# A change to a kernel

A Trainium2 kernel in raw Bass. Each change is traced through the code before it is run; then its result is given, and at the end why.

## The inputs

From the reference program:

~~~python
kernel_name = 'mk_decoder_postln_d1_seqx_r2_18be3a'
~~~

The reference program's inputs, by name, type and shape:

~~~text
x: float32 [16, 256, 2048]
ctx_4096: float32 [16, 256, 2048]
L0_ffn_W_base: float32 [2048, 2048]
L0_ffn_gate_W: float32 [8, 2048]
L0_ffn_A: float32 [8, 8, 2048]
L0_ffn_B: float32 [8, 2048, 8]
~~~

## The kernel

This version passes the check below. Parts that the changes do not touch are left out, as marked.

~~~python
from contextlib import ExitStack
import numpy as np
import concourse.bass as bass
from concourse import mybir
F32 = mybir.dt.float32
F16 = mybir.dt.float16
BF16 = mybir.dt.bfloat16
I32 = mybir.dt.int32
U32 = mybir.dt.uint32
ALU = mybir.AluOpType
ACT = mybir.ActivationFunctionType
AX = mybir.AxisListType
P = 128
L = 2048
C = 256
R = C // P
KT = L // P
BANK = 512
# ... lines 19 to 22 left out
AG = ER + EXPERTS
# ... lines 24 to 26 left out
HALF = L // 2
KC = 2
PREFETCHED = 3
def after(eng, sem, value):
    if isinstance(value, int) and value <= 0:
        return
    eng.wait_ge(sem, value)
class Chain:
    def __init__(self, nc, eng, sem, pad):
        self.eng, self.sem, self.base, self.count = eng, sem, 0, 0
        self.pad_memset, self.pad = nc.vector.memset, pad[:]
    def link(self, instruction):
        self.count += 1
        instruction.then_inc(self.sem, 1)
        self.eng.wait_ge(self.sem, self.base + self.count)
    def settle(self):
        self.pad_memset(self.pad, 0.0)
    def mark(self):
        done, self.count = self.count, 0
        self.base = self.base + done
        return done
def batch_slots(eng, chain, nb, slot, links):
    for n in (-2, -1, 0, 1):
        slot(n, n // 2, n % 2)
        if chain:
            chain.mark()
    if nb > 4:
        start = chain.base - 2 * links if chain else 0
        with eng.Fori(1, (nb - 2) // 2) as m:
            for parity in range(2):
                n = 2 * m + parity
                if chain:
                    chain.base, chain.count = n * links + start, 0
                slot(n, m, parity)
                if chain:
                    assert chain.count == links, (chain.count, links)
        if chain:
            chain.base, chain.count = start + (nb - 2) * links, 0
    for n in (nb - 2, nb - 1):
        slot(n, n // 2, n % 2)
        if chain:
            chain.mark()
# ... lines 69 to 84 left out
def chunk_rows(w_chunks, c):
    at = c * KC * BANK
    return w_chunks[at // L, :, at % L:at % L + KC * BANK]
def wait_stored(eng, stored, nb):
    for per_tile in stored:
        for sem in per_tile:
            eng.wait_ge(sem, 16 * (nb // 2))
def attention_pass(nc, src, ctx_in, x2_out, w_chunks, b_rows, ag_in, consts, stored, eps_column, tag):
    nb = src.shape[0] // C
    w_rows = w_chunks.rearrange("c p o -> (c p) o")
    PIECES = 2 * R
    with ExitStack() as st:
        def sb(name, shape, dt):
            return st.enter_context(nc.sbuf_tensor(f"{name}_{tag}", shape, dt))
        def sem(name):
# ... lines 100 to 109 stand in the diff
        u_t = sb("u_t", [P, HALF // P, C], BF16)
        power = sb("power", [P, 4, C], BF16)
        fwd = sb("fwd", [P, HALF // P, 2 * PAIRS], BF16)
        inv = sb("inv", [P, 4, BANK], BF16)
        junk, junk_w = sb("junk", [P, HALF], BF16), sb("junk_w", [P, HALF], BF16)
# ... lines 115 to 118 left out
        rs1, nb1 = sb("rs1", [P, R], F32), sb("nb1", [P, R], F32)
# ... lines 120 to 128 left out
        sumsq = [sb(f"sumsq{i}", [P, PIECES], F32) for i in range(2)]
        sumall = [sb(f"sumall{i}", [P, PIECES], F32) for i in range(2)]
        scale = [sb(f"scale{i}", [P, 1], F32) for i in range(2)]
        iscale = [sb(f"iscale{i}", [P, 1], F32) for i in range(2)]
        lscale = [sb(f"lscale{i}", [P, 1], F32) for i in range(2)]
        rowmax, nmax = sb("rowmax", [P, R], F32), sb("nmax", [P, R], F32)
# ... lines 135 to 151 stand in the diff
        vhi_done, vlo_done = sem("vhi_done"), sem("vlo_done")
        fwd_done, sq_done, inv_done = sem("fwd_done"), sem("sq_done"), sem("inv_done")
        g_free = [sem(f"g_free{r}") for r in range(R)]
# ... lines 155 to 177 stand in the diff
                        if isinstance(n, int) and n == 0:
                            sp.dma_start(w_tile[0:ER, :], b_rows).then_inc(w_loaded, 16)
                        else:
                            sp.dma_start(w_tile[:], w_rows[bass.ds((n - 1) * P, P), :]).then_inc(w_loaded, 16)
                def store(n, parity):
                    if is_batch(n, nb):
                        for r in range(R):
                            sp.wait_ge(x2_ready[r], n + 1)
                            sp.dma_start(x2_out[bass.ds(n * C + r * P, P), :], x2buf[parity][:, r]).then_inc(stored[parity][r], 16)
                def load_x(n, parity):
                    if is_batch(n, nb):
                        for r in range(R):
                            after(sp, ctx_added, CG * (n - 2) + NBANK * (r + 1))
# ... lines 191 to 203 stand in the diff
                batch_slots(sp, None, nb, slot, 0)
                sp.wait_ge(stored[0][0], 16)
# ... lines 206 to 210 left out
                store(nb - 1, (nb - 1) % 2)
                for r in range(R):
                    sp.wait_ge(stored[0][r], 16 * (nb // 2))
                sp.wait_ge(prefetched, 16 * (PREFETCHED + 2))
            @block.gpsimd
            def _(pool):
                g = nc.gpsimd
                chain = Chain(nc, pool, pool_step, consts["pad"])
                def settle():
                    g.tensor_tensor(pool_pad[:], columns[:, MINUS_ONE], columns[:, MINUS_ONE], ALU.mult)
                def norm_steps(i, mv, eps_at, rstd, nbias, ready):
                    g.tensor_tensor(var_eps[i][:], mv[:, :, 1], columns[:, eps_at], ALU.add)
                    chain.link(g.tensor_tensor(nmean[i][:], mv[:, :, 0], columns[:, MINUS_ONE], ALU.mult))
                    chain.link(g.tensor_tensor(rstd, var_eps[i][:], columns[:, MINUS_HALF], ALU.pow))
                    g.tensor_tensor(nbias, nmean[i][:], rstd, ALU.mult).then_inc(ready, 1)
                def slot(n, half, parity):
                    cur, nxt, n2 = is_batch(n, nb), is_batch(n + 1, nb), is_batch(n + 2, nb)
                    other = 1 - parity
                    def fold(r):
                        if n2:
# ... lines 231 to 254 stand in the diff
                        for r in range(R):
# ... lines 256 to 299 stand in the diff
                            at = slice(i * HALF, (i + 1) * HALF)
                            act.wait_ge(w_loaded, 16 * (n + 3))
                            after(act, w_squared, 2 * (n + 2) + i)
                            if isinstance(n, int) and n == -2:
                                act.wait_ge(w_cleared, 1)
                                nc.scalar.activation(junk_w[0:ER, :], w_tile[0:ER, at], ACT.Square,
                                                     accum_out=w_sumsq[0:ER, i:i + 1]).then_inc(w_squared, 1)
# ... lines 307 to 318 stand in the diff
                            nc.scalar.activation(x2buf[parity][:, 0], x2buf[parity][:, 0], ACT.Identity, bias=nb2[:, 0:1],
                                                 scale=rs2[:, 0:1]).then_inc(x2_ready[0], 1)
                    def softmax_exp(r):
                        if nxt:
                            after(act, p_ready, R * n + r + 1)
# ... lines 324 to 361 stand in the diff
                v = nc.vector
                chain = Chain(nc, dve, dve_step, consts["pad"])
                v.memset(w_sumsq[:], 0.0).then_inc(w_cleared, 1)
                def slot(n, half, parity):
                    cur, nxt, n2 = is_batch(n, nb), is_batch(n + 1, nb), is_batch(n + 2, nb)
                    other = 1 - parity
                    def x2_stats(j):
# ... lines 369 to 382 stand in the diff
                            chain.link(v.tensor_reduce(gmax[:, r:r + 1], ps_g[r][:, 1:BANK], AX.X, ALU.max, apply_absolute_value=True))
# ... lines 384 to 390 stand in the diff
                                after(dve, stored[parity][r], 16 * half)
                            dve.wait_ge(context_done, CG * n + j + 1)
# ... lines 393 to 407 stand in the diff
                        chain.settle()
                        v.bn_aggr(mv2[:, 1], stats2[:, 1].rearrange("p a b -> p (a b)")).then_inc(mv2_ready, 1)
                    def softmax_max(r):
                        if nxt:
                            dve.wait_ge(sim_done, R * (n + 1) + r + 1)
                            dve.wait_ge(scale_ready, n + 2)
                            chain.link(v.tensor_reduce(rowmax[:, r:r + 1], ps_s[r][:, 0:C], AX.X, ALU.max))
                            v.tensor_scalar(nmax[:, r:r + 1], rowmax[:, r:r + 1], iscale[other][:], -(C ** -0.5), ALU.mult,
                                            ALU.mult).then_inc(nmax_ready, 1)
                    def softmax_norm(r):
                        if nxt:
                            dve.wait_ge(exp_done, R * (n + 1) + r + 1)
                            chain.link(v.reciprocal(rinv[:, r:r + 1], psum_e[:, r:r + 1]))
                            chain.link(v.tensor_scalar(p_hi[:, r], expd[:, r], rinv[:, r:r + 1], None, ALU.mult))
                            v.scalar_tensor_tensor(p_lo[:, r], expd[:, r], rinv[:, r:r + 1], p_hi[:, r], ALU.mult,
                                                   ALU.subtract).then_inc(p_ready, 1)
                    def x_stats(r):
                        if n2:
                            dve.wait_ge(x_loaded[parity][r], 16 * (half + 2))
                            for b in range(NBANK):
                                ins = v.bn_stats(stats[:, r, b], xbuf[parity][:, r, b * BANK:(b + 1) * BANK])
                            chain.link(ins)
                            if r == 0:
                                after(dve, mv1_free, n + 2)
                            chain.settle()
                            ins = v.bn_aggr(mv1[:, r], stats[:, r].rearrange("p a b -> p (a b)"))
                            if r == 0:
# ... lines 435 to 460 stand in the diff
                        dve.wait_ge(w_reduced, 1)
                        scale_steps(nc, chain, consts["w_scale"][:], consts["w_iscale"][:], w_total_all[:], tmp[:, 0:1])
                batch_slots(dve, chain, nb, slot, 16)
            @block.tensor
            def _(pe):
# ... lines 466 to 485 stand in the diff
                                ins = nc.tensor.transpose(out[:, i * P:(i + 1) * P], u_rows[:, r, i * P:(i + 1) * P], ident16[:])
                        ins.then_inc(t_filled, 1)
# ... lines 488 to 526 stand in the diff
                            if m == 3:
                                pe.wait_ge(sq_done, 4 * (n + 1) + 1)
                            for k in range(HALF // P):
                                ins = nc.tensor.matmul(ps_t[m % 3][:, 0:C], fwd[:, k, m * P:(m + 1) * P], u_t[:, k, :],
                                                       start=(k == 0), stop=(k == HALF // P - 1))
                            ins.then_inc(fwd_done, 1)
                        logits(1)
                        pe.wait_ge(sq_done, 4 * (n + 2))
                        for r in range(R):
# ... lines 536 to 539 left out
                            for m in range(4):
                                ins = nc.tensor.matmul(ps_g[r][:], power[:, m, r * P:(r + 1) * P], inv[:, m, :],
                                                       start=(m == 0), stop=(m == 3))
                            ins.then_inc(inv_done, 1)
# ... lines 544 to 554 left out
def feed_forward(nc, x2, out, w_chunks, b_rows, consts, x2_stored):
    NT = x2.shape[0] // P
    CHUNKS = NBANK * KT // KC
    BUFFERS = PREFETCHED + 2
    with ExitStack() as st:
        def sb(name, shape, dt):
            return st.enter_context(nc.sbuf_tensor(f"{name}_f", shape, dt))
        def sem(name):
            return st.enter_context(nc.semaphore(f"{name}_f"))
# ... lines 564 to 570 left out
        ag_raw = consts["ag_raw"][:].rearrange("p (k c) -> p k c", k=KT)
        b_raw = y[0]
        chunk = [c[:] for c in consts["chunks"]]
        chunk += [y[1][:, i * KC * BANK:(i + 1) * KC * BANK].rearrange("p (k c) -> p k c", k=KC) for i in range(2)]
        ag_sumsq, ag_total = sb("ag_sumsq", [P, 2], F32), sb("ag_total", [P, 2], F32)
        ag_scale, ag_iscale = sb("ag_scale", [P, 2], F32), sb("ag_iscale", [P, 2], F32)
        stats, mv = sb("stats", [P, NBANK, 6], F32), sb("mv", [P, R, 2], F32)
# ... lines 578 to 584 stand in the diff
        top_f = sb("top_f", [P, 2], F32)
# ... lines 586 to 590 left out
        ident, ident16 = consts["ident"], consts["ident_bf16"]
        expert_ids, columns = consts["expert_ids"], consts["columns"]
        w_scale, w_iscale = consts["w_scale"], consts["w_iscale"]
        def pb(name, shape, dt):
            return st.enter_context(nc.psum_tensor(f"{name}_f", shape, dt))
        ps_y = [pb(f"ps_y{j}", [P, BANK], F32) for j in range(NBANK)]
        ps_a, ps_h = pb("ps_a", [P, BANK], F32), pb("ps_h", [P, 2, BANK], BF16)
        ps_t = [pb(f"ps_t{i}", [P, BANK], F32) for i in range(2)]
# ... lines 599 to 605 left out
        t_filled, hi_done, t_free = sem("t_filled"), sem("hi_done"), sem("t_free")
        a_done, a_read, nmax_ready, exp_done, h_ready = sem("a_done"), sem("a_read"), sem("nmax_ready"), sem("exp_done"), sem("h_ready")
# ... lines 608 to 634 left out
        with nc.Block() as block:
# ... lines 636 to 725 left out
            def _(dve):
# ... lines 727 to 732 left out
                def slot(t, half, parity):
                    cur, nxt = is_batch(t, NT), is_batch(t + 1, NT)
                    def bank_out(j):
# ... lines 736 to 738 left out
                        at = slice(j * BANK, (j + 1) * BANK)
                        v.scalar_tensor_tensor(y[parity][:, at], ps_y[j][:], w_iscale[:], xn[parity][:, at], ALU.mult,
                                               ALU.add).then_inc(evacuated, 1)
                    def low_half(q):
                        if nxt:
                            dve.wait_ge(hi_done, 4 * (t + 1) + q + 1)
                            v.tensor_tensor(x_lo[1 - parity][:, 4 * q:4 * q + 4, :], ps_t[q % 2][:].rearrange("p (k c) -> p k c", k=4),
                                            x_hi[1 - parity][:, 4 * q:4 * q + 4, :], ALU.subtract).then_inc(t_free, 1)
# ... lines 747 to 749 left out
                    if not cur:
# ... lines 751 to 755 left out
                        for i, cols in enumerate((slice(0, ER), slice(ER, AG))):
                            dve.wait_ge(ag_hi_done, i + 1)
                            v.scalar_tensor_tensor(ag_t[:, :, AG + cols.start:AG + cols.stop], ag_raw[:, :, cols], ag_scale[:, i:i + 1],
                                                   ag_t[:, :, cols], ALU.mult, ALU.subtract).then_inc(ag_split, 1)
# ... lines 760 to 762 left out
                        v.scalar_tensor_tensor(b_stack[ER:P, 1], b_raw[ER:P, :], w_scale[ER:P, :], b_stack[ER:P, 0], ALU.mult,
                                               ALU.subtract).then_inc(b_split, 1)
                        for c in range(4, 8):
# ... lines 766 to 773 stand in the diff
                    chain.link(v.tensor_reduce(tmp2[:], ag[:, ER:AG], AX.X, ALU.max))
                    v.tensor_scalar(nmax[:], tmp2[:], -1.0, None, ALU.mult).then_inc(nmax_ready, 1)
                    dve.wait_ge(exp_done, t + 1)
                    chain.settle()
                    chain.link(v.max(top[:], probs[:]))
                    chain.settle()
# ... lines 780 to 820 left out
            def _(pe):
                def slot(t, half, parity):
                    cur, nxt = is_batch(t, NT), is_batch(t + 1, NT)
                    other = 1 - parity
                    def transposed_bank(q):
                        if nxt:
                            if q == 0:
                                after(pe, x_loaded[other], 16 * (half + 1))
                            after(pe, t_free, 4 * (t + 1) + q - 1)
                            for i in range(4):
                                k = 4 * q + i
                                ins = nc.tensor.transpose(ps_t[q % 2][:, i * P:(i + 1) * P], xn[other][:, k * P:(k + 1) * P], ident[:])
                            ins.then_inc(t_filled, 1)
# ... lines 834 to 860 left out
                    for i in range(2):
                        ins = nc.tensor.transpose(ps_h[:, i, 0:P], h_parts[:, 2 * i:2 * i + 2].rearrange("p a b -> p (a b)"), ident16[:])
# ... lines 863 to 878 left out
def setup(nc, consts):
    with ExitStack() as st:
        ident_ready = st.enter_context(nc.semaphore("ident_ready"))
        with nc.Block() as block:
            @block.sync
            def _(sp):
                sp.dma_start(consts["ident"][:], consts["ident_dram"]).then_inc(ident_ready, 16)
                sp.dma_start(consts["expert_ids"][:], consts["expert_dram"]).then_inc(ident_ready, 16)
            @block.vector
            def _(dve):
# ... lines 889 to 894 stand in the diff
    nb = x.shape[0] // C
    TOP = 7
    BITS = L.bit_length() - 1
    with ExitStack() as st:
        def sb(name, shape, dt):
            return st.enter_context(nc.sbuf_tensor(f"{name}_c", shape, dt))
        def sem(name):
            return st.enter_context(nc.semaphore(f"{name}_c"))
        rows = sb("rows", [P, R, L], F32)
# ... lines 904 to 913 left out
        ident = consts["ident"]
        ps_t = [st.enter_context(nc.psum_tensor(f"ps_t{i}_c", [P, BANK], F32)) for i in range(2)]
        ps_f = [st.enter_context(nc.psum_tensor(f"ps_f{i}_c", [P, BANK], F32)) for i in range(2)]
        ps_c = [st.enter_context(nc.psum_tensor(f"ps_c{i}_c", [P, BANK], F32)) for i in range(2)]
# ... lines 918 to 920 left out
        t_filled, t_copied, fwd_done, squared = sem("t_filled"), sem("t_copied"), sem("fwd_done"), sem("squared")
# ... lines 922 to 1052 left out
def guard_flag(nc, consts, flag):
    with ExitStack() as st:
        bound, most, most_all = consts["g_lags"], consts["most"], consts["most_all"]
        reduced, step = [st.enter_context(nc.semaphore(x)) for x in ("reduced", "flag_step")]
        with nc.Block() as block:
# ... lines 1058 to 1062 left out
            def _(dve):
                nc.vector.scalar_tensor_tensor(bound[:], consts["g_energy"][:], L / 32.0, consts["g_lags"][:], ALU.mult,
                                               ALU.add).then_inc(step, 1)
# ... lines 1066 to 1070 left out
def x2_in_place(nc, stored, nb):
    with nc.Block() as block:
        @block.sync
        def _(sp):
            wait_stored(sp, stored, nb)
def decoder_layer(nc, x, ctx_in, w_chunks, ag_in, b_rows, fwd_dram, inv_dram, ident_dram, expert_dram, forward_dram,
                  inverse_dram, out):
    rows = x.shape[0]
    x2 = nc.dram_tensor("x2_scratch", (rows, L), F32, kind="Internal").ap()
    z = nc.dram_tensor("z_scratch", (rows, L), F32, kind="Internal").ap()
    with ExitStack() as st:
        def sb(name, shape, dt):
            return st.enter_context(nc.sbuf_tensor(name, shape, dt))
        def stored_sems(tag):
            return [[st.enter_context(nc.semaphore(f"stored{i}{r}_{tag}")) for r in range(R)] for i in range(2)]
# ... lines 1086 to 1091 stand in the diff
            chunks=[sb(f"chunk{c}", [P, KC, BANK], F32) for c in range(PREFETCHED)],
            most=sb("most", [P, 1], F32), most_all=sb("most_all", [P, 1], F32),
# ... lines 1094 to 1134 left out
~~~

## The check

Each version is built for the chip and then run in the instruction-level simulator with its race detector on. The run must end, and the outputs must be finite and agree with the reference within bounds. A version can fail by a data race, a semaphore race, a deadlock, NaN or inf, wrong values, a read of memory that it has not written, or a refusal by the build. The simulator fills memory that was never written with NaN and refuses most reads of bytes that still belong to an earlier tile.

## Change 1, to the kernel above

~~~diff
--- before.py
+++ after.py
@@ -100,10 +100,11 @@
             return st.enter_context(nc.semaphore(f"{name}_{tag}"))
         x2buf = [sb(f"x2buf{i}", [P, R, L], F32) for i in (1, 0)][::-1]
         xbuf = [sb(f"xbuf{i}", [P, R, L], F32) for i in range(2)]
-        cbuf = [sb(f"cbuf{i}", [P, R, L], F32) for i in range(2)]
-        v_hi, v_lo = sb("v_hi", [P, R, L], F16), sb("v_lo", [P, R, L], F16)
+        cbuf = sb("cbuf", [P, R, L], F32)
+        v_hi = [sb(f"v_hi{i}", [P, R, L], F16) for i in range(2)]
+        v_lo = [sb(f"v_lo{i}", [P, R, L], F16) for i in range(2)]
         q_hi, q_lo = sb("q_hi", [P, KT, C], F16), sb("q_lo", [P, KT, C], F16)
-        k_hi, k_lo = sb("k_hi", [P, KT, C], F16), sb("k_lo", [P, KT, C], F16)
+        k_both = sb("k_both", [P, KT, 2, C], F16)
         p_hi, p_lo = sb("p_hi", [P, R, C], F16), sb("p_lo", [P, R, C], F16)
         expd = sb("expd", [P, R, C], F32)
         u_rows = sb("u_rows", [P, R, HALF], BF16)
@@ -135,17 +136,18 @@
         psum_e, rinv = sb("psum_e", [P, R], F32), sb("rinv", [P, R], F32)
         gmax = sb("gmax", [P, R], F32)
         ident = consts["ident"]
-        ident16 = consts["ident_bf16"]
+        ident16, ident_f16 = consts["ident_bf16"], consts["ident_f16"]
         g_lags, g_energy, columns = consts["g_lags"], consts["g_energy"], consts["columns"]
         ps_t = [st.enter_context(nc.psum_tensor(f"ps_t{i}_{tag}", [P, BANK], F32)) for i in range(3)]
         ps_c = [st.enter_context(nc.psum_tensor(f"ps_c{i}_{tag}", [P, BANK], F32)) for i in range(2)]
         ps_s = [st.enter_context(nc.psum_tensor(f"ps_s{i}_{tag}", [P, BANK], F32)) for i in range(R)]
         ps_g = [st.enter_context(nc.psum_tensor(f"ps_g_{tag}", [P, BANK], F32)), ps_s[0]]
         x_loaded = [[sem(f"x_loaded{i}{r}") for r in range(R)] for i in range(2)]
-        c_loaded = [[sem(f"c_loaded{i}{r}") for r in range(R)] for i in range(2)]
+        c_loaded = [sem(f"c_loaded{r}") for r in range(R)]
         prefetched = sem("prefetched")
         tables_loaded = sem("tables_loaded")
-        folded, x1_ready, ln1_ready = sem("folded"), sem("x1_ready"), sem("ln1_ready")
+        folded, ln1_ready = sem("folded"), sem("ln1_ready")
+        x1_ready = [sem(f"x1_ready{r}") for r in range(R)]
         sumsq_done, sumall_done, scale_ready = sem("sumsq_done"), sem("sumall_done"), sem("scale_ready")
         t_filled, hi_done, t_free = sem("t_filled"), sem("hi_done"), sem("t_free")
         sim_done, nmax_ready, exp_done, p_ready = sem("sim_done"), sem("nmax_ready"), sem("exp_done"), sem("p_ready")
@@ -155,23 +157,40 @@
         context_done, ctx_added = sem("context_done"), sem("ctx_added")
         ln2_ready, x2_ready = sem("ln2_ready"), [sem(f"x2_ready{r}") for r in range(R)]
         dve_step, pool_step = sem("dve_step"), sem("pool_step")
-        u_copied, c_scaled = sem("u_copied"), sem("c_scaled")
+        evac_even, evac_odd = sem("evac_even"), sem("evac_odd")
         w_cleared = sem("w_cleared")
         w_loaded, w_squared, w_summed, w_reduced = sem("w_loaded"), sem("w_squared"), sem("w_summed"), sem("w_reduced")
         mv1_ready, mv2_ready, mv1_free = sem("mv1_ready"), sem("mv2_ready"), sem("mv1_free")
-        TB = 18
-        TS = 16
+        ORDER = "k0 k1 k2 q0 k3 q1 k4 q2 k5 q3 k6 q4 k7 q5 u0 q6 u1 q7".split()
+        SHORT = [name for name in ORDER if name[0] != "q"]
+        TQ, TB = KT // 4 * R, len(ORDER)
+        EVAC = len(SHORT) // 2
+        def bank_at(p):
+            kind, i = ORDER[p][0], int(ORDER[p][1])
+            return (kind, i, 0) if kind == "u" else (kind, i // 4, 4 * (i % 4))
+        def emptied(p):
+            if ORDER[p][0] == "q":
+                return t_free, TQ, int(ORDER[p][1]) + 1
+            e = SHORT.index(ORDER[p])
+            return (evac_even, evac_odd)[e % 2], EVAC, e // 2 + 1
         W_TILES = L // P + 1
         assert nb == L // P
         CG = R * NBANK
+        def bank_of_halves(p):
+            kind, r, kk = bank_at(p)
+            bank = ps_t[p % 3][:]
+            if kind == "k":
+                return (k_both[:, kk:kk + 4, :, r * P:(r + 1) * P],
+                        bank.bitcast(F16).rearrange("p (k h c) -> p k h c", k=4, h=2))
+            return u_t[:, :, r * P:(r + 1) * P], bank.bitcast(BF16).rearrange("p (k c) -> p k c", c=P)
         with nc.Block() as block:
             @block.sync
             def _(sp):
-                def load_context(n, parity):
+                def load_context(n):
                     if is_batch(n, nb):
-                        after(sp, vlo_done, PIECES * (n - 1))
                         for r in range(R):
-                            sp.dma_start(cbuf[parity][:, r], ctx_in[bass.ds(n * C + r * P, P), :]).then_inc(c_loaded[parity][r], 16)
+                            after(sp, vlo_done, R * (n - 1) + r + 1)
+                            sp.dma_start(cbuf[:, r], ctx_in[bass.ds(n * C + r * P, P), :]).then_inc(c_loaded[r], 16)
                 def load_weights(n):
                     if is_batch(n, W_TILES):
                         after(sp, w_squared, 2 * n)
@@ -191,13 +210,13 @@
                             sp.dma_start(xbuf[parity][:, r], src[bass.ds(n * C + r * P, P), :]).then_inc(x_loaded[parity][r], 16)
                 def slot(n, half, parity):
                     if isinstance(n, int) and n == -2:
+                        load_context(0)
                         load_x(0, 0)
-                        load_context(0, 0)
                         load_weights(0)
                         sp.dma_start(fwd[:], consts["fwd_dram"]).then_inc(tables_loaded, 16)
                         sp.dma_start(inv[:], consts["inv_dram"]).then_inc(tables_loaded, 16)
                     else:
-                        load_context(n + 2, parity)
+                        load_context(n + 2)
                         load_weights(n + 2)
                         store(n - 1, 1 - parity)
                         load_x(n + 2, parity)
@@ -231,24 +250,26 @@
                             pool.wait_ge(x_loaded[parity][r], 16 * (half + 2))
                             g.tensor_tensor(u_rows[:, r], xbuf[parity][:, r, 0:HALF], xbuf[parity][:, r, HALF:L],
                                             ALU.subtract).then_inc(folded, 1)
-                    def value_low(i):
-                        if nxt:
-                            r, at = i // 2, slice(i % 2 * HALF, (i % 2 + 1) * HALF)
-                            pool.wait_ge(vhi_done, R * (n + 1) + r + 1)
-                            g.tensor_tensor(v_lo[:, r, at], cbuf[other][:, r, at], v_hi[:, r, at], ALU.subtract).then_inc(vlo_done, 1)
+                    def scale_context(r):
+                        if n2:
+                            pool.wait_ge(vhi_done, R * (n + 2) + r + 1)
+                            settle()
+                            chain.link(g.tensor_scalar(cbuf[:, r], cbuf[:, r], scale[parity][:], 1.0, ALU.mult, ALU.mult))
+                    def value_low(r, i):
+                        if n2:
+                            at = slice(i * HALF, (i + 1) * HALF)
+                            ins = g.tensor_tensor(v_lo[parity][:, r, at], cbuf[:, r, at], v_hi[parity][:, r, at], ALU.subtract)
+                            if i == 1:
+                                ins.then_inc(vlo_done, 1)
                     def reduce_context():
                         if n2:
                             pool.wait_ge(sumsq_done, PIECES * (n + 3))
                             settle()
                             g.partition_all_reduce(sumall[parity][:], sumsq[parity][:], P,
                                                    bass.bass_isa.ReduceOp.add).then_inc(sumall_done, 1)
-                    first = isinstance(n, int) and n == -2
-                    if not first:
-                        reduce_context()
+                    reduce_context()
                     if n2:
                         after(pool, t_filled, TB * (n + 2))
-                    value_low(0)
-                    value_low(1)
                     fold(0)
                     if cur:
                         pool.wait_ge(mv2_ready, n + 1)
@@ -256,44 +277,45 @@
                             after(pool, x2_ready[r], n)
                         norm_steps(1, mv2, EPS_AT, rs2[:], nb2[:], ln2_ready)
                     fold(1)
-                    value_low(2)
+                    scale_context(0)
+                    value_low(0, 0)
                     if n2:
                         pool.wait_ge(mv1_ready, n + 3)
-                        after(pool, x1_ready, R * (n + 2))
+                        for r in range(R):
+                            after(pool, x1_ready[r], n + 2)
                         g.tensor_tensor(mean_sq[:], mv1[:, :, 0], mv1[:, :, 0], ALU.mult)
                         norm_steps(0, mv1, eps_column, rs1[:], nb1[:], ln1_ready)
                         pool.wait_ge(ln1_ready, n + 3)
                         g.tensor_tensor(g_energy[:, bass.ds((n + 2) * R, R)], mean_sq[:], mv1[:, :, 1], ALU.add).then_inc(mv1_free, 1)
-                    value_low(3)
-                    if first:
-                        reduce_context()
-                    if n2:
-                        pool.wait_ge(scale_ready, n + 3)
-                        settle()
-                        for r in range(R):
-                            g.tensor_scalar(cbuf[parity][:, r], cbuf[parity][:, r], scale[parity][:], 1.0, ALU.mult,
-                                            ALU.mult).then_inc(c_scaled, 1)
+                    value_low(0, 1)
+                    scale_context(1)
+                    value_low(1, 0)
+                    value_low(1, 1)
                     if isinstance(n, int) and n == nb - 1:
                         pool.wait_ge(w_summed, 1)
                         g.partition_all_reduce(w_total_all[:], w_total[:], P, bass.bass_isa.ReduceOp.add).then_inc(w_reduced, 1)
-                batch_slots(pool, chain, nb, slot, 4)
+                batch_slots(pool, chain, nb, slot, 6)
             @block.scalar
             def _(act):
                 def slot(n, half, parity):
                     cur, nxt, n2 = is_batch(n, nb), is_batch(n + 1, nb), is_batch(n + 2, nb)
                     other = 1 - parity
-                    def transposed_high(q):
-                        act.wait_ge(t_filled, TB * (n + 1) + q + 1)
-                        r, kk = (q // 4) % 2, 4 * (q % 4)
-                        bank = ps_t[q % 3][:].rearrange("p (k c) -> p k c", k=4)
-                        hi = q_hi if q < CG else k_hi
-                        nc.scalar.activation(hi[:, kk:kk + 4, r * P:(r + 1) * P], bank, ACT.Copy).then_inc(hi_done, 1)
+                    def emptied_bank(p):
+                        if nxt and (ORDER[p][0] == "q" or emptied(p)[0] is evac_even):
+                            act.wait_ge(t_filled, TB * (n + 1) + p + 1)
+                            kind, r, kk = bank_at(p)
+                            if kind == "q":
+                                bank = ps_t[p % 3][:].rearrange("p (k c) -> p k c", k=4)
+                                nc.scalar.activation(q_hi[:, kk:kk + 4, r * P:(r + 1) * P], bank, ACT.Copy).then_inc(hi_done, 1)
+                            else:
+                                dst, bank = bank_of_halves(p)
+                                nc.scalar.activation(dst, bank, ACT.Copy).then_inc(evac_even, 1)
                     def square_context(i):
                         if n2:
                             r, at = i // 2, i % 2 * HALF
-                            act.wait_ge(c_loaded[parity][r], 16 * (half + 2))
+                            act.wait_ge(c_loaded[r], 16 * (n + 3))
                             after(act, sumsq_done, PIECES * (n + 2) + i)
-                            nc.scalar.activation(junk[:], cbuf[parity][:, r, at:at + HALF], ACT.Square,
+                            nc.scalar.activation(junk[:], cbuf[:, r, at:at + HALF], ACT.Square,
                                                  accum_out=sumsq[parity][:, i:i + 1]).then_inc(sumsq_done, 1)
                     def square_weights(i):
                         if is_batch(n + 2, W_TILES):
@@ -307,12 +329,12 @@
                             else:
                                 nc.scalar.activation(junk_w[:], w_tile[:, at], ACT.Square,
                                                      accum_out=w_sumsq[:, bass.ds(2 * (n + 2) + i, 1)]).then_inc(w_squared, 1)
-                    def normalise1(r):
+                    def normalise1():
                         if n2:
                             act.wait_ge(ln1_ready, n + 3)
-                            act.wait_ge(folded, R * (n + 2) + r + 1)
-                            nc.scalar.activation(xbuf[parity][:, r], xbuf[parity][:, r], ACT.Identity, bias=nb1[:, r:r + 1],
-                                                 scale=rs1[:, r:r + 1]).then_inc(x1_ready, 1)
+                            act.wait_ge(folded, R * (n + 2) + 1)
+                            nc.scalar.activation(xbuf[parity][:, 0], xbuf[parity][:, 0], ACT.Identity, bias=nb1[:, 0:1],
+                                                 scale=rs1[:, 0:1]).then_inc(x1_ready[0], 1)
                     def normalise2():
                         if cur:
                             act.wait_ge(ln2_ready, n + 1)
@@ -324,38 +346,37 @@
                             act.wait_ge(nmax_ready, R * (n + 1) + r + 1)
                             nc.scalar.activation(expd[:, r], ps_s[r][:, 0:C], ACT.Exp, bias=nmax[:, r:r + 1],
                                                  scale=lscale[other][:], accum_out=psum_e[:, r:r + 1]).then_inc(exp_done, 1)
-                    first = isinstance(n, int) and n == -2
-                    if first:
-                        normalise1(0)
-                        normalise1(1)
                     for j in range(CG):
+                        emptied_bank(2 * j)
+                        emptied_bank(2 * j + 1)
+                        if 1 <= j <= PIECES:
+                            square_context(j - 1)
+                        if j >= 6 and not (isinstance(n, int) and n == -2):
+                            square_weights(j - 6)
+                    for p in range(2 * CG, TB):
+                        emptied_bank(p)
+                    def value_high(r):
+                        if n2:
+                            after(act, context_done, CG * (n + 1))
+                            act.wait_ge(scale_ready, n + 3)
+                            nc.scalar.activation(v_hi[parity][:, r], cbuf[:, r], ACT.Copy, scale=scale[parity][:]).then_inc(vhi_done, 1)
+                    def guard_squares(m):
                         if nxt:
-                            transposed_high(2 * j)
-                            transposed_high(2 * j + 1)
-                        if j in (0, 2, 4, 6):
-                            square_context(j // 2)
-                        elif j in (3, 5):
-                            square_weights(j // 2 - 1)
-                    if nxt:
-                        after(act, context_done, CG * (n + 1))
-                        nc.scalar.activation(v_hi[:, 0], cbuf[other][:, 0], ACT.Copy).then_inc(vhi_done, 1)
-                        for r in range(R):
-                            act.wait_ge(t_filled, TB * (n + 1) + TS + r + 1)
-                            bank = ps_t[(TS + r) % 3][:].bitcast(BF16).rearrange("p (k c) -> p k c", c=P)
-                            nc.scalar.activation(u_t[:, :, r * P:(r + 1) * P], bank, ACT.Copy).then_inc(u_copied, 1)
-                        nc.scalar.activation(v_hi[:, 1], cbuf[other][:, 1], ACT.Copy).then_inc(vhi_done, 1)
-                    if nxt:
-                        after(act, inv_done, R * (n + 1))
-                        for m in range(4):
+                            after(act, inv_done, R * (n + 1))
                             act.wait_ge(fwd_done, 4 * (n + 1) + m + 1)
                             nc.scalar.activation(power[:, m], ps_t[m % 3][:, 0:C], ACT.Square).then_inc(sq_done, 1)
+                    value_high(0)
+                    guard_squares(0)
+                    value_high(1)
+                    for m in range(1, 4):
+                        guard_squares(m)
                     softmax_exp(0)
                     normalise2()
-                    if not first:
-                        normalise1(0)
+                    if isinstance(n, int) and n == -2:
+                        square_weights(0)
+                        square_weights(1)
+                    normalise1()
                     softmax_exp(1)
-                    if not first:
-                        normalise1(1)
                 batch_slots(act, None, nb, slot, 0)
             @block.vector
             def _(dve):
@@ -369,14 +390,17 @@
                         dve.wait_ge(ctx_added, CG * n + j + 1)
                         r, b = j // NBANK, j % NBANK
                         return v.bn_stats(stats2[:, r, b], x2buf[parity][:, r, b * BANK:(b + 1) * BANK])
-                    def transposed_low(q):
-                        if nxt:
-                            r, kk = (q // 4) % 2, 4 * (q % 4)
+                    def emptied_bank(p):
+                        if nxt and ORDER[p][0] == "q":
+                            kind, r, kk = bank_at(p)
                             at = (slice(None), slice(kk, kk + 4), slice(r * P, (r + 1) * P))
-                            bank = ps_t[q % 3][:].rearrange("p (k c) -> p k c", k=4)
-                            hi, lo = (q_hi, q_lo) if q < CG else (k_hi, k_lo)
-                            after(dve, hi_done, TS * (n + 1) + q + 1)
-                            v.tensor_tensor(lo[at], bank, hi[at], ALU.subtract).then_inc(t_free, 1)
+                            bank = ps_t[p % 3][:].rearrange("p (k c) -> p k c", k=4)
+                            dve.wait_ge(hi_done, TQ * (n + 1) + int(ORDER[p][1]) + 1)
+                            v.tensor_tensor(q_lo[at], bank, q_hi[at], ALU.subtract).then_inc(t_free, 1)
+                        elif nxt and emptied(p)[0] is evac_odd:
+                            dve.wait_ge(t_filled, TB * (n + 1) + p + 1)
+                            dst, bank = bank_of_halves(p)
+                            v.tensor_copy(dst, bank).then_inc(evac_odd, 1)
                     def guard_lags(r):
                         if cur:
                             dve.wait_ge(inv_done, R * n + r + 1)
@@ -384,7 +408,8 @@
                             v.tensor_tensor(g_lags[:, bass.ds(n * R + r, 1)], gmax[:, r:r + 1], ps_g[r][:, 0:1],
                                             ALU.subtract).then_inc(g_free[r], 1)
                     for j in range(CG):
-                        transposed_low(2 * j)
+                        emptied_bank(2 * j)
+                        emptied_bank(2 * j + 1)
                         if cur:
                             r, b = j // NBANK, j % NBANK
                             if b == 0:
@@ -393,15 +418,14 @@
                             v.scalar_tensor_tensor(x2buf[parity][:, r, b * BANK:(b + 1) * BANK], ps_c[j % 2][:], iscale[parity][:],
                                                    xbuf[parity][:, r, b * BANK:(b + 1) * BANK], ALU.mult,
                                                    ALU.add).then_inc(ctx_added, 1)
-                            if j and not nxt:
+                            if j:
                                 x2_stats(j - 1)
-                        transposed_low(2 * j + 1)
-                        if j == 3:
+                        if j == 0:
                             guard_lags(1)
+                    for p in range(2 * CG, TB):
+                        emptied_bank(p)
                     if cur:
-                        for j in range(CG) if nxt else (CG - 1,):
-                            ins = x2_stats(j)
-                        chain.link(ins)
+                        chain.link(x2_stats(CG - 1))
                         after(dve, ln2_ready, n)
                         chain.settle()
                         chain.link(v.bn_aggr(mv2[:, 0], stats2[:, 0].rearrange("p a b -> p (a b)")))
@@ -435,26 +459,27 @@
                                 chain.link(ins)
                             else:
                                 ins.then_inc(mv1_ready, 1)
-                    softmax_max(0)
-                    x_stats(0)
-                    first = isinstance(n, int) and n == -2
-                    if first:
-                        x_stats(1)
                     if n2:
                         dve.wait_ge(sumall_done, n + 3)
                         chain.link(v.tensor_reduce(tmp[:, 0:1], sumall[parity][:], AX.X, ALU.add))
                         scale_steps(nc, chain, scale[parity][:], iscale[parity][:], tmp[:, 0:1], tmp2[:, 0:1])
                         v.tensor_scalar(lscale[parity][:], iscale[parity][:], C ** -0.5, None, ALU.mult).then_inc(scale_ready, 1)
-                    if not first:
-                        x_stats(1)
+                    x_stats(0)
+                    softmax_max(0)
+                    x_stats(1)
                     softmax_norm(0)
                     guard_lags(0)
-                    softmax_max(1)
-                    softmax_norm(1)
+                    if n2:
+                        dve.wait_ge(ln1_ready, n + 3)
+                        dve.wait_ge(folded, R * (n + 2) + 2)
+                        v.tensor_scalar(xbuf[parity][:, 1], xbuf[parity][:, 1], rs1[:, 1:2], nb1[:, 1:2], ALU.mult,
+                                        ALU.add).then_inc(x1_ready[1], 1)
                     if cur:
                         dve.wait_ge(ln2_ready, n + 1)
                         v.tensor_scalar(x2buf[parity][:, 1], x2buf[parity][:, 1], rs2[:, 1:2], nb2[:, 1:2], ALU.mult,
                                         ALU.add).then_inc(x2_ready[1], 1)
+                    softmax_max(1)
+                    softmax_norm(1)
                     if isinstance(n, int) and n == nb - 1:
                         dve.wait_ge(w_squared, W_TILES)
                         v.tensor_reduce(w_total[:], w_sumsq[:], AX.X, ALU.add).then_inc(w_summed, 1)
@@ -466,20 +491,28 @@
                 def slot(n, half, parity):
                     cur, nxt = is_batch(n, nb), is_batch(n + 1, nb)
                     other = 1 - parity
-                    def transposed_bank(q):
-                        after(pe, t_free, TS * (n + 1) + max(q - 2, 0))
-                        r, kk = (q // 4) % 2, 4 * (q % 4)
-                        bank = ps_t[q % 3]
-                        if q < CG and q % 4 == 0:
-                            pe.wait_ge(x1_ready, R * (n + 1) + r + 1)
-                        if CG <= q < 2 * CG and q % 4 == 0:
-                            pe.wait_ge(c_scaled, R * (n + 1) + r + 1)
-                        if q < 2 * CG:
-                            rows = xbuf[other] if q < CG else cbuf[other]
+                    def transposed_bank(p):
+                        if not nxt:
+                            return
+                        if p >= 3:
+                            emptied_by, counts, count = emptied(p - 3)
+                            pe.wait_ge(emptied_by, counts * (n + 1) + count)
+                        bank = ps_t[p % 3]
+                        kind, r, kk = bank_at(p)
+                        if kind == "q":
+                            if kk == 0:
+                                pe.wait_ge(x1_ready[r], n + 2)
                             for i in range(4):
-                                ins = nc.tensor.transpose(bank[:, i * P:(i + 1) * P], rows[:, r, (kk + i) * P:(kk + i + 1) * P], ident[:])
+                                ins = nc.tensor.transpose(bank[:, i * P:(i + 1) * P], xbuf[other][:, r, (kk + i) * P:(kk + i + 1) * P], ident[:])
+                        elif kind == "k":
+                            if kk == 0:
+                                pe.wait_ge(vlo_done, R * (n + 1) + r + 1)
+                            out = bank[:].bitcast(F16)
+                            for i in range(8):
+                                half_rows = (v_hi, v_lo)[i % 2][other]
+                                ins = nc.tensor.transpose(out[:, i * P:(i + 1) * P], half_rows[:, r, (kk + i // 2) * P:(kk + i // 2 + 1) * P],
+                                                          ident_f16[:])
                         else:
-                            r = q - 2 * CG
                             pe.wait_ge(folded, R * (n + 1) + r + 1)
                             out = bank[:].bitcast(BF16)
                             for i in range(HALF // P):
@@ -488,39 +521,41 @@
                     def context(j):
                         if j == 0:
                             pe.wait_ge(p_ready, R * (n + 1))
-                            pe.wait_ge(vlo_done, PIECES * (n + 1))
                         after(pe, ctx_added, CG * n + j - 1)
                         r, b = j // NBANK, j % NBANK
                         terms = [(p_hi, v_hi), (p_hi, v_lo), (p_lo, v_hi)]
                         for i in range(3 * R):
                             pp, vv = terms[i % 3]
                             d = i // 3
-                            ins = nc.tensor.matmul(ps_c[j % 2][:], pp[:, d, r * P:(r + 1) * P], vv[:, d, b * BANK:(b + 1) * BANK],
+                            ins = nc.tensor.matmul(ps_c[j % 2][:], pp[:, d, r * P:(r + 1) * P], vv[parity][:, d, b * BANK:(b + 1) * BANK],
                                                    start=(i == 0), stop=(i == 3 * R - 1))
                         ins.then_inc(context_done, 1)
                     def logits(r):
                         after(pe, exp_done, R * n + r + 1)
-                        terms = [(q_hi, k_hi), (q_hi, k_lo), (q_lo, k_hi)]
+                        terms = [(q_hi, 0), (q_hi, 1), (q_lo, 0)]
                         for i in range(3 * KT):
-                            qq, kk = terms[i % 3]
+                            qq, part = terms[i % 3]
                             k = i // 3
-                            ins = nc.tensor.matmul(ps_s[r][:, 0:C], qq[:, k, r * P:(r + 1) * P], kk[:, k, :],
+                            ins = nc.tensor.matmul(ps_s[r][:, 0:C], qq[:, k, r * P:(r + 1) * P], k_both[:, k, part, :],
                                                    start=(i == 0), stop=(i == 3 * KT - 1))
                         ins.then_inc(sim_done, 1)
+                    for p in range(3):
+                        transposed_bank(p)
                     for j in range(CG):
-                        if nxt:
-                            transposed_bank(2 * j)
                         if cur:
                             context(j)
-                        if nxt:
-                            transposed_bank(2 * j + 1)
+                        for p in (2 * j + 3, 2 * j + 4):
+                            if p < TB:
+                                transposed_bank(p)
                     if nxt:
-                        transposed_bank(16)
-                        transposed_bank(17)
-                        pe.wait_ge(t_free, TS * (n + 2))
+                        for p in (ORDER.index("k6"), ORDER.index("k7"), ORDER.index("q3")):
+                            emptied_by, counts, count = emptied(p)
+                            pe.wait_ge(emptied_by, counts * (n + 1) + count)
                         after(pe, g_free[1], n + 1)
                         logits(0)
-                        pe.wait_ge(u_copied, R * (n + 2))
+                        pe.wait_ge(t_free, TQ * (n + 2))
+                        for evac in (evac_even, evac_odd):
+                            pe.wait_ge(evac, EVAC * (n + 2))
                         if isinstance(n, int) and n == -1:
                             pe.wait_ge(tables_loaded, 32)
                         for m in range(4):
@@ -578,7 +613,7 @@
         rs, nb_ = sb("rs", [P, R], F32), sb("nb", [P, R], F32)
         var_eps, nmean = sb("var_eps", [P, R], F32), sb("nmean", [P, R], F32)
         tmp, tmp2 = sb("tmp", [P, 2], F32), sb("tmp2", [P, 1], F32)
-        ag, ag2 = sb("ag", [P, AG], F32), sb("ag2", [P, AG], F32)
+        ag = sb("ag", [P, AG], F32)
         nmax = sb("nmax", [P, 1], F32)
         probs = sb("probs", [P, EXPERTS], F32)
         top, top_i = sb("top", [P, 8], F32), sb("top_i", [P, 8], U32)
@@ -766,8 +801,8 @@
                             chunk_lo(c)
                         return
                     dve.wait_ge(a_done, t + 1)
-                    chain.link(v.tensor_copy(ag2[:], ps_a[:, AG:2 * AG]))
-                    v.tensor_tensor(ag[:], ps_a[:, 0:AG], ag2[:], ALU.add).then_inc(a_read, 1)
+                    chain.link(v.tensor_copy(ag[:], ps_a[:, AG:2 * AG]))
+                    v.tensor_tensor(ag[:], ps_a[:, 0:AG], ag[:], ALU.add).then_inc(a_read, 1)
                     dve.wait_ge(a_read, t + 1)
                     v.tensor_scalar(ag[:, 0:ER], ag[:, 0:ER], ag_iscale[:, 0:1], None, ALU.mult)
                     chain.link(v.tensor_scalar(ag[:, ER:AG], ag[:, ER:AG], ag_iscale[:, 1:2], None, ALU.mult))
@@ -889,6 +924,7 @@
                 for at, value in ((EPS4_AT, EPS / 4), (EPS_AT, EPS), (MINUS_ONE, -1.0), (MINUS_HALF, -0.5)):
                     nc.vector.memset(consts["columns"][:, at], value)
                 dve.wait_ge(ident_ready, 32)
+                nc.vector.tensor_copy(consts["ident_f16"][:], consts["ident"][:])
                 nc.vector.tensor_copy(consts["ident_bf16"][:], consts["ident"][:]).then_inc(ident_ready, 1)
                 dve.wait_ge(ident_ready, 33)
 def autocorrelation(nc, x, z, forward_dram, inverse_dram, consts, stored_before):
@@ -1086,6 +1122,7 @@
         nb = rows // C
         consts = dict(
             ident=sb("ident", [P, P], F32), ident_bf16=sb("ident_bf16", [P, P], BF16),
+            ident_f16=sb("ident_f16", [P, P], F16),
             columns=sb("columns", [P, 4, R], F32), pad=sb("pad", [P, 1], F32), expert_ids=sb("expert_ids", [P, EXPERTS], F32),
             g_lags=sb("g_lags", [P, rows // P], F32), g_energy=sb("g_energy", [P, rows // P], F32),
             xn0=sb("xn0", [P, L], F32), ag_raw=sb("ag_raw", [P, KT * AG], F32),
~~~

### Trace

1. Hunks in order.
- Buffers: `cbuf` becomes single; `v_hi`, `v_lo` become two each; `k_hi`, `k_lo` merge into `k_both` [P,KT,2,C].
- Semaphores: `c_loaded` goes per row, `x1_ready` per row; `evac_even`/`evac_odd` replace `u_copied`/`c_scaled`. `ORDER` sets 18 bank fills over three `ps_t` banks.
- SP: `load_context` waits on `vlo_done` per row; context loads first.
- Pool: `scale_context`, `value_low` now work on batch n+2; links 4 to 6.
- ACT: `emptied_bank`, `value_high` with `scale=`, `guard_squares` interleaved, `normalise1` for row 0 only.
- DVE: `q_lo` plus odd evacuations, interleaved `x2_stats`, `guard_lags(1)` at j=0, scale earlier, row 1 of x1.
- PE: fp16 transposes of `v_hi`/`v_lo`, new waits, logits from `k_both`.
- Feed-forward: `ag2` dropped, `ag` used in place. Setup: `ident_f16`.

2. Space. `cbuf` loses 2·2048·4 = 16384 B per partition. The second `v_hi` and `v_lo` add 8192 each. `k_both` is 16·2·256·2 = 16384, equal to the old pair. Net growth in attention is the 256 B of `ident_f16`. Many allocations are left out, so no total can be formed. Feed-forward gains 256 B and loses AG·4.

3. Fill and empty counts. Positions: k0 0, k1 1, k2 2, q0 3, k3 4, q1 5, k4 6, q2 7, k5 8, q3 9, k6 10, q4 11, k7 12, q5 13, u0 14, q6 15, u1 16, q7 17. `SHORT` holds ten names, so `EVAC` is 5; even k and u0 go to ACT, odd k and u1 to DVE. `TQ` = 4·2 = 8. Each counter has one incrementing engine, in rising order: `hi_done` ACT, `t_free` DVE, `evac_even` ACT, `evac_odd` DVE. Slot -1: p=3 waits `evac_even` ≥ 1 (k0, bank 0); p=17 (bank 2) waits u0, `evac_even` ≥ 5. In slot 5 these are 31 and 35. No count is off.

4. First three fills: are the banks free from the previous slot's `fwd` matmuls? PE passed `pe.wait_ge(sq_done, 4 * (n + 2))` in that slot, so ACT has read all four. Before the forward matmuls PE waits `t_free` and both `evac` totals. Closed both ways.

5. Layout. Transpose i writes columns i·128 with part i%2 and chunk i//2; the bank is 2048 B = 1024 fp16, viewed `(k h c)` with k=4, h=2, c=128. Destination `k_both[:, kk:kk+4, :, ...]` is [P,4,2,128]. These match. In and out are both fp16, and the Trainium skill's PSUM page says transposes write the input dtype and that unit-step even runs starting on a 4-byte boundary land at their own addresses. Reads by ACT and DVE of 2-byte PSUM data are legal.

6. Who writes what k0 reads? In slot n PE waits `vlo_done` ≥ 2(n+1)+r+1, for batch n+1. Pool increments only on the second half; per Q7 core, both halves run in sequence, and completion needs all cores, so the first half is covered. Pool had waited `vhi_done`, so `v_hi` follows too. `context` lost its `vlo_done` wait, but PE passed both row waits one slot earlier.

7. Is `v_hi[parity]` overwritten while batch n still uses it? `value_high` for batch n+2 waits `context_done` ≥ 8(n+1), all of batch n. `v_lo[parity]` is written after `vhi_done`, hence after the same wait.

8. Single `cbuf`. SP loads row r of batch n+1 after `vlo_done` ≥ 2n+r+1, the last reader of batch n's row. ACT squares and `v_hi` precede `vhi_done`; Pool then scales in place with `chain.link`, whose wait separates it from `value_low`. Values: `v_hi` is the rounded scaled context from raw `cbuf`, and `v_lo` subtracts it from the scaled `cbuf`, so any rounding gap goes into `v_lo`. Next load's `c_loaded[r]` increment comes after ACT's wait on the former, through `vhi_done` and `vlo_done`.

9. Does `ACT.Copy` accept a [P,1] scale? The skill's activation page gives scale as an immediate or a per-partition pointer, though its tables page mentions special Copy operand handling without details. The builder's treatment of a Copy with a pointer scale is not printed; this stays a small refusal risk.

10. Cycle search, slot n. ACT's squares need `c_loaded`, resting on `vlo_done` from slot n-1. Pool's `reduce_context` needs only those squares; DVE's scale needs `sumall_done`; `value_high(0)` needs scale. Pool's `fold` needs all 18 fills, which need evacuations by ACT and DVE that precede those waits. `value_high(1)` stands behind `guard_squares(0)`, needing `fwd_done`; PE's `logits(0)` there needs earlier-slot `exp_done` and `g_free[1]` from DVE's j=0. PE's m=3 needs one square, which comes earlier in ACT. `softmax_exp(0)` follows. `softmax_exp(1)` needs `normalise1`, needing `ln1_ready`, after `mv1_ready` from `x_stats(1)`, which precedes DVE's wait for exp. No cycle.

11. Contexts against fills: DVE at j first empties 2j and 2j+1, filled before PE's `context(j)`; PE's fills 2j+3 and 2j+4 need 2j and 2j+1 emptied. `context(j)` waits `ctx_added` ≥ 8n+j-1. At j=0 `guard_lags(1)` waits `inv_done` ≥ 2n+2 from slot n-1. In order.

12. Ends. Slot -2: `load_context(0)` has values -1 and 0, so no wait; square_weights runs for both halves near the end and unblocks `load_weights(1)`. Slot 14 has n2 false, slot 15 nxt false: the new functions skip. Weight squares end in slot 14 (17 tiles), before DVE's reduction in slot 15.

13. Chains. Pool: 2+2 norm links plus 2 scale links = 6 in middle slots. Edge marks are 4,4,6,6 = 20; start = 20-12 = 8, and n=2 gives 2·6+8 = 20. DVE still links one `x2_stats`, and the others only move, so 16 stands.

14. Row 1 of x1 on DVE: it waits `ln1_ready` and `folded` ≥ 2(n+2)+2, so Pool has read the raw row; bn_stats read it earlier on DVE. `rs1`, `nb1` are reused only after both `x1_ready` counts. Load of batch n+2 waits `ctx_added`. PE's q4 waits `x1_ready[1]`.

15. Logits(0) waits k6 (`evac_even` +4), k7 (`evac_odd` +4), q3 (`t_free` +4): all k and row 0 of q. `logits(1)` follows the `t_free` total. `scale[parity]` is rewritten only after Pool's next reduce, hence after its readers.

16. `ag`: the copy is linked, then an aligned in-place add with one PSUM input. Its first write is one instruction earlier, with only DVE's own link between, so ordering against other readers is unchanged. `ident_f16` is written before the copy that increments `ident_ready`, on one engine with a wait on 33.

17. Forecast: no fault found. The riskiest new access is the single `cbuf` reload, closed by `after(sp, vlo_done, R * (n - 1) + r + 1)`. Residual doubt lies in unseen space and Copy's pointer scale. The version is expected to pass.

Verdict before the run: it passes the check (chance of passing: 77 in 100).

### Result

The version passed the check.

## Why change 1 passed

A near version was refused by the build:

~~~text
ValueError: I-294: Engine Pool is invalid for TensorScalarPtr instruction. Must be DVE. A scalar_tensor_tensor runs only on the Vector engine (DVE), and the compiler refuses the program. Use nc.vector.scalar_tensor_tensor
  line 295, in _: batch_slots(pool, chain, nb, slot, 4)
  line 50, in batch_slots: slot(n, n // 2, n % 2)
  line 290, in slot: value_low(0)
  line 256, in value_low: g.scalar_tensor_tensor(v_lo[parity][:, r], cbuf[:, r], scale[parity][:], v_hi[parity][:, r], ALU.mult,
~~~

From that version to this one (the hunks that bear on the fault; 7 others are left out):

~~~diff
--- before.py
+++ after.py
@@ -251,9 +251,15 @@
                             g.tensor_tensor(u_rows[:, r], xbuf[parity][:, r, 0:HALF], xbuf[parity][:, r, HALF:L],
                                             ALU.subtract).then_inc(folded, 1)
-                    def value_low(r):
+                    def scale_context(r):
                         if n2:
                             pool.wait_ge(vhi_done, R * (n + 2) + r + 1)
-                            g.scalar_tensor_tensor(v_lo[parity][:, r], cbuf[:, r], scale[parity][:], v_hi[parity][:, r], ALU.mult,
-                                                   ALU.subtract).then_inc(vlo_done, 1)
+                            settle()
+                            chain.link(g.tensor_scalar(cbuf[:, r], cbuf[:, r], scale[parity][:], 1.0, ALU.mult, ALU.mult))
+                    def value_low(r, i):
+                        if n2:
+                            at = slice(i * HALF, (i + 1) * HALF)
+                            ins = g.tensor_tensor(v_lo[parity][:, r, at], cbuf[:, r, at], v_hi[parity][:, r, at], ALU.subtract)
+                            if i == 1:
+                                ins.then_inc(vlo_done, 1)
                     def reduce_context():
                         if n2:
@@ -274,6 +278,6 @@
                         norm_steps(1, mv2, EPS_AT, rs2[:], nb2[:], ln2_ready)
                     fold(1)
-                    if not first:
-                        value_low(0)
+                    scale_context(0)
+                    value_low(0, 0)
                     if n2:
                         pool.wait_ge(mv1_ready, n + 3)
@@ -284,14 +288,12 @@
                         pool.wait_ge(ln1_ready, n + 3)
                         g.tensor_tensor(g_energy[:, bass.ds((n + 2) * R, R)], mean_sq[:], mv1[:, :, 1], ALU.add).then_inc(mv1_free, 1)
-                    if not first:
-                        value_low(1)
-                    if first:
-                        reduce_context()
-                        value_low(0)
-                        value_low(1)
+                    value_low(0, 1)
+                    scale_context(1)
+                    value_low(1, 0)
+                    value_low(1, 1)
                     if isinstance(n, int) and n == nb - 1:
                         pool.wait_ge(w_summed, 1)
                         g.partition_all_reduce(w_total_all[:], w_total[:], P, bass.bass_isa.ReduceOp.add).then_inc(w_reduced, 1)
-                batch_slots(pool, chain, nb, slot, 4)
+                batch_slots(pool, chain, nb, slot, 6)
             @block.scalar
             def _(act):
~~~

It holds because every new Pool operation is a form Pool accepts. The most fragile place is the low half of the value split, which must scale the single `cbuf` and subtract `v_hi` on Pool.

This version does it in two operations. `chain.link(g.tensor_scalar(cbuf[:, r], cbuf[:, r], scale[parity][:], 1.0, ALU.mult, ALU.mult))` scales in place after `vhi_done`. Then `g.tensor_tensor(v_lo[parity][:, r, at], cbuf[:, r, at], v_hi[parity][:, r, at], ALU.subtract)` reads the scaled row. The link's wait orders the two, and `vlo_done` rises only with the second half, so SP cannot reload the row early.

The near version fused both into `g.scalar_tensor_tensor(v_lo[parity][:, r], ...)`. Its message says "Engine Pool is invalid for TensorScalarPtr instruction. Must be DVE", and gives the rule: a `scalar_tensor_tensor` runs only on DVE. The rule comes from the message. The traceback reaches `value_low(0)`.

The two added links make six in a middle slot (four norm, two scale), and `batch_slots(pool, chain, nb, slot, 6)` agrees.

On a chip. No chip run of this version is shown, and a pass in the simulator leaves that open.

The trace in hindsight. The forecast was right. Step 8 came nearest to the deciding place: it closed the in-place scaling with `chain.link` and the reload with `vlo_done`. It did not ask whether Pool accepts each operation, which is what the near version failed. Step 13's count holds: 4, 4, 6, 6 give 20, start is 8, and slot 2 begins at 20.

The pass settles step 9's doubt, for this check, about `ACT.Copy` with a per-partition `scale`, and step 2's doubt about space, whose total rested on left-out allocations.

To carry over. When arithmetic on Pool is rearranged, check each instruction form against its engine: by the message, `scalar_tensor_tensor` belongs on DVE only. If it is split into two Pool operations, check the wait between them and the links counted per slot.
